# A change to a kernel

A Trainium2 kernel in Tile for eight cores. Each change is traced through the code before it is run; then its result is given, and at the end why.

## The inputs

From the reference program:

~~~python
kernel_name = 'mk_xattn_seq_d2_seqx_r4_de43a6'
~~~

The reference program's inputs, by name, type and shape, before any split over the cores:

~~~text
x: bfloat16 [16, 128, 256]
ctx_768: bfloat16 [16, 128, 192]
L0_xattn_ln1_w: bfloat16 [256]
L0_xattn_ln1_b: bfloat16 [256]
L0_xattn_ln2_w: bfloat16 [192]
L0_xattn_ln2_b: bfloat16 [192]
L0_xattn_ln3_w: bfloat16 [256]
L0_xattn_ln3_b: bfloat16 [256]
L0_xattn_Wq: bfloat16 [256, 256]
L0_xattn_Wkv: bfloat16 [192, 512]
L0_xattn_Wproj: bfloat16 [256, 256]
L0_xattn_bproj: bfloat16 [256]
L0_xattn_W1: bfloat16 [256, 1024]
L0_xattn_b1: bfloat16 [1024]
L0_xattn_W2: bfloat16 [1024, 256]
L0_xattn_b2: bfloat16 [256]
L1_xattn_norm_w: bfloat16 [256]
L1_xattn_wq: bfloat16 [256, 256]
L1_xattn_wkv: bfloat16 [192, 512]
L1_xattn_wout: bfloat16 [256, 256]
~~~

## The kernel

This version passes the check below. Lines that stand in the diff are not repeated here, as marked.

~~~python
import numpy as np
import ml_dtypes
import concourse.tile as tile
import concourse.bass as bass
from concourse import mybir
from concourse.replica_groups import PhysicalAddress, logical_to_physical_core_id
from concourse.kernels.custom_comms.operand import get_peer_info
BF = mybir.dt.bfloat16
F32 = mybir.dt.float32
ACT = mybir.ActivationFunctionType
OP = mybir.AluOpType
AX = mybir.AxisListType
CORES = ("core_a", "core_b", "hbm")
def input_shard_spec():
    return {"x": (CORES, None, None), "ctx_768": (CORES, None, None)}
def _consts():
    p = np.arange(128)
    eye = np.eye(128)
    blk = (p[:, None] // 16 == p[None, :] // 16)
    bf = np.zeros((128, 768), np.float32)
    bf[:, 0:128] = -eye
    bf[:, 128:256] = blk
    bf[:, 256:384] = 1.0
    bf[:, 512:640] = eye
    inv = 1.0 / 10000.0 ** (np.arange(0, 16, 2, dtype=np.float32) / 16)
    d = p % 16
    fr = inv[d % 8][:, None] * np.arange(128, dtype=np.float32)[None, :]
    f32 = np.zeros((128, 258), np.float32)
    f32[:, 0:128] = np.cos(fr)
    f32[:, 128:256] = np.sin(fr) * np.where(d < 8, -1.0, 1.0)[:, None]
    mk = np.stack([(p // 16) % 2 == 0, (p // 16) % 2 == 1], 1).astype(np.float32)
    ind = np.zeros((8, 8, 128), np.float32)
    ind[np.arange(8), np.arange(8), :] = 1.0
    ind4 = np.zeros((4, 2, 128), np.float32)
    ind4[np.arange(4), np.arange(4) % 2, :] = 1.0
    b = ml_dtypes.bfloat16
    return bf.astype(b), f32, np.concatenate([eye, mk], 1).astype(b), ind.reshape(8, 1024).astype(b), ind4.reshape(4, 256).astype(b)
LIMIT = 1e20
SH = 34
def kernel(tc, ins, outs):
    nc = tc.nc
    out = outs[0]
    T, V, S, G = nc.tensor, nc.vector, nc.scalar, nc.gpsimd
    ET = mybir.EngineType
    cbf_np, cf_np, id_np, ind_np, ind4_np = _consts()
    cbf_d = nc.inline_tensor(cbf_np, name="cbf")
    cf_d = nc.inline_tensor(cf_np, name="cf32")
    id_d = nc.inline_tensor(id_np, name="idm")
    ind_d = nc.inline_tensor(ind_np, name="ind8")
    ind4_d = nc.inline_tensor(ind4_np, name="ind4")
    with (
        tc.sbuf_pool(name="w", bufs=1) as wp,
        tc.sbuf_pool(name="a", bufs=1) as ap,
        tc.sbuf_pool(name="r", bufs=2) as rp,
        tc.psum_pool(name="ps", bufs=1) as pp,
    ):
        x = [wp.tile([128, 256], BF, name=f"x{b}") for b in range(2)]
        y = [wp.tile([128, 192], BF, name=f"y{b}") for b in range(2)]
        cbf = wp.tile([128, 768], BF, name="cbf")
        cf = wp.tile([128, 258], F32, name="cf")
        idm = wp.tile([128, 130], BF, name="idm")
        mk = wp.tile([128, 2], F32, name="mk")
        ind = wp.tile([8, 8, 128], BF, name="ind")
        ind4 = wp.tile([4, 2, 128], BF, name="ind4")
        wq0 = wp.tile([128, 2, 256], BF, name="wq0")
        wkv0 = wp.tile([96, 2, 512], BF, name="wkv0")
        wp0 = wp.tile([128, 2, 256], BF, name="wp0")
        w1 = wp.tile([128, 2, 1024], BF, name="w1")
        w2 = wp.tile([128, 8, 256], BF, name="w2")
# ... lines 70 to 132 stand in the diff
        C = range(2)
        mv = [ap.tile([128, 2, 2], F32, name=f"mv{b}") for b in B]
        rs = [ap.tile([128, 2], F32, name=f"rs{b}") for b in B]
        xh = [ap.tile([128, 256], BF, name=f"xh{b}") for b in B]
        yh = [ap.tile([128, 192], BF, name=f"yh{b}") for b in B]
        xnT = [ap.tile([128, 2, 128], BF, name=f"xnT{b}") for b in B]
        ynT = [ap.tile([96, 2, 128], BF, name=f"ynT{b}") for b in B]
# ... lines 140 to 256 stand in the diff
                    mx = rp.tile([128, 4, 4], BF, name="mx")
                    for g in range(4):
                        gs = slice(32 * g, 32 * g + 32)
                        s1 = big([128, 4, 128])
                        for c in C:
# ... lines 262 to 363 stand in the diff
                for c in C:
# ... lines 365 to 431 stand in the diff
        T.matmul(cnt_ps[0:1, :], lhsT=cbf[:, 256:257], rhs=good[:], start=True, stop=True)
        cnt = ap.tile([1, 1], F32, name="cnt")
        V.tensor_reduce(out=cnt[:], in_=cnt_ps[0:1, :], axis=AX.X, op=OP.add)
        cnti = ap.tile([1, 1], mybir.dt.int32, name="cnti")
# ... lines 436 to 442 stand in the diff
            for arm in tc.SwitchCoreId([ET.Pool]):
                me = arm.logical % 8
                rank_pa = lambda r: PhysicalAddress.from_phys(logical_to_physical_core_id(arm.logical - me + r, arm.node_id_4), node_id=arm.node_id_4)
                if me == 0:
                    total = 0
                    for r in range(1, 8):
                        src = rank_pa(r)
                        total += bin(get_peer_info(src, arm.pa).peer_dma_mask).count("1")
                    cc.wait_entry_barrier(synchronizes=[every[:]])
                    cc.wait_inc(recv, total, acquire=[every[:]])
                else:
                    peer = get_peer_info(arm.pa, rank_pa(0))
                    cc.remote_dma(every[:, me, :], mine[:].rearrange("p b c -> p (b c)"), remote_sem=recv, pid=peer.peer_pid, routing_id=peer.peer_routing_id, dma_engine_mask=peer.peer_dma_mask)
        pid = nc.sync.partition_id()
        ov = out.rearrange("(r b) p c -> b p r c", b=2)
        nc.sync.dma_start(out=out[0:2].rearrange("b p c -> p b c"), in_=mine[:], cond=pid == 0)
        for b in range(2):
            nc.sync.dma_start(out=ov[b][:, 1:], in_=every[:].rearrange("p r (b c) -> p b r c", b=2)[:, b, 1:], cond=pid == 0)
~~~

## The check

Each version is built for the chip and then run in the instruction-level simulator with its race detector on. The run must end, and the outputs must be finite and agree with the reference within bounds. A version can fail by a data race, a semaphore race, a deadlock, NaN or inf, wrong values, a read of memory that it has not written, or a refusal by the build. The simulator fills memory that was never written with NaN and refuses most reads of bytes that still belong to an earlier tile. Tile gives a tile its slot at its first write; tiles of one tag take their slots in the order in which the code first writes them, while other ready work may be reordered; a deadlock over slots is found when the kernel is built.

## Change 1, to the kernel above

~~~diff
--- before.py
+++ after.py
@@ -70,63 +70,69 @@
         wq1 = wp.tile([128, 2, 256], BF, name="wq1")
         wkv1 = wp.tile([96, 2, 512], BF, name="wkv1")
         wo1 = wp.tile([128, 2, 256], BF, name="wo1")
-        va = wp.tile([8, 128], BF, name="va")
+        va = [wp.tile([4, 128], BF, name=f"va{i}") for i in range(2)]
         vb = wp.tile([6, 128], BF, name="vb")
         b1r = wp.tile([8, 128], BF, name="b1r")
         b4r = wp.tile([4, 128], BF, name="b4r")
         bpr = wp.tile([1, 256], BF, name="bpr")
         one = wp.tile([1, 128], BF, name="one")
-        cva = wp.tile([128, 8], F32, name="cva")
+        cva = [wp.tile([128, 4], F32, name=f"cva{i}") for i in range(2)]
         cvb = wp.tile([128, 6], F32, name="cvb")
-        S.preload_act_table_set('natural_log_exp_and_others')
-        V.memset(va[:], 0.0)
-        V.memset(one[:], 1.0)
         eps5 = wp.tile([128, 1], F32, name="eps5")
         csh = wp.tile([128, 1], F32, name="csh")
         mhalf = wp.tile([128, 1], F32, name="mhalf")
-        V.memset(mhalf[:], -0.5)
-        V.memset(eps5[:], 1e-5)
-        V.memset(csh[:], 0.5 * SH * float(np.log(2.0)))
+        VX0 = [ap.tile([128, 16, 17], BF, name=f"VX0{b}") for b in range(2)]
+        VX1 = [ap.tile([128, 16, 17], BF, name=f"VX1{b}") for b in range(2)]
         L = "L0_xattn_"
         r2 = lambda n, p: ins[n].rearrange("(r p) -> r p", p=p)
+        V.memset(va[1][:], 0.0)
         nc.sync.dma_start(out=x[0][:], in_=ins["x"][0])
-        nc.scalar.dma_start(out=y[0][:], in_=ins["ctx_768"][0])
-        nc.gpsimd.dma_start(out=idm[:], in_=id_d[:])
-        nc.sync.dma_start(out=va[0:2, :], in_=r2(L + "ln1_w", 128))
-        nc.scalar.dma_start(out=wq0[:], in_=ins[L + "Wq"].rearrange("(c p) n -> p c n", p=128))
-        nc.gpsimd.dma_start(out=va[4:6, 0:96], in_=r2(L + "ln2_w", 96))
-        nc.sync.dma_start(out=va[2:4, :], in_=r2(L + "ln1_b", 128))
-        nc.gpsimd.dma_start(out=va[6:8, 0:96], in_=r2(L + "ln2_b", 96))
+        nc.sync.dma_start(out=y[0][:], in_=ins["ctx_768"][0])
+        nc.scalar.dma_start(out=idm[:], in_=id_d[:])
+        nc.scalar.dma_start(out=va[0][0:2, :], in_=r2(L + "ln1_w", 128))
+        nc.scalar.dma_start(out=va[0][2:4, :], in_=r2(L + "ln1_b", 128))
+        S.preload_act_table_set('natural_log_exp_and_others')
+        nc.gpsimd.dma_start(out=va[1][0:2, 0:96], in_=r2(L + "ln2_w", 96))
+        nc.gpsimd.dma_start(out=va[1][2:4, 0:96], in_=r2(L + "ln2_b", 96))
+        nc.sync.dma_start(out=wq0[:], in_=ins[L + "Wq"].rearrange("(c p) n -> p c n", p=128))
         nc.sync.dma_start(out=wkv0[:], in_=ins[L + "Wkv"].rearrange("(c p) n -> p c n", p=96))
         nc.sync.dma_start(out=x[1][:], in_=ins["x"][1])
         nc.sync.dma_start(out=y[1][:], in_=ins["ctx_768"][1])
-        nc.gpsimd.dma_start(out=bpr[:], in_=ins[L + "bproj"].rearrange("(a n) -> a n", a=1))
         nc.sync.dma_start(out=wkv1[:], in_=ins["L1_xattn_wkv"].rearrange("(c p) n -> p c n", p=96))
         nc.sync.dma_start(out=wp0[:], in_=ins[L + "Wproj"].rearrange("(c p) n -> p c n", p=128))
+        nc.sync.dma_start(out=cf[:], in_=cf_d[:])
+        nc.sync.dma_start(out=cbf[:], in_=cbf_d[:])
+        nc.gpsimd.dma_start(out=bpr[:], in_=ins[L + "bproj"].rearrange("(a n) -> a n", a=1))
+        nc.gpsimd.dma_start(out=vb[0:2, :], in_=r2(L + "ln3_w", 128))
+        nc.gpsimd.dma_start(out=vb[2:4, :], in_=r2(L + "ln3_b", 128))
+        nc.gpsimd.dma_start(out=vb[4:6, :], in_=r2("L1_xattn_norm_w", 128))
         nc.gpsimd.dma_start(out=b4r[0:2, :], in_=r2(L + "bproj", 128))
         nc.gpsimd.dma_start(out=b4r[2:4, :], in_=r2(L + "b2", 128))
         nc.gpsimd.dma_start(out=ind4[:], in_=ind4_d[:].rearrange("p (a b) -> p a b", b=128))
-        nc.gpsimd.dma_start(out=vb[0:2, :], in_=r2(L + "ln3_w", 128))
-        nc.gpsimd.dma_start(out=vb[2:4, :], in_=r2(L + "ln3_b", 128))
-        nc.gpsimd.dma_start(out=vb[4:6, :], in_=r2("L1_xattn_norm_w", 128))
         nc.gpsimd.dma_start(out=b1r[:], in_=r2(L + "b1", 128))
         nc.gpsimd.dma_start(out=ind[:], in_=ind_d[:].rearrange("p (a b) -> p a b", b=128))
-        nc.sync.dma_start(out=cf[:], in_=cf_d[:])
-        nc.sync.dma_start(out=cbf[:], in_=cbf_d[:])
         nc.sync.dma_start(out=w1[:], in_=ins[L + "W1"].rearrange("(c p) n -> p c n", p=128))
         nc.sync.dma_start(out=w2[:], in_=ins[L + "W2"].rearrange("(c p) n -> p c n", p=128))
         nc.sync.dma_start(out=wq1[:], in_=ins["L1_xattn_wq"].rearrange("(c p) n -> p c n", p=128))
         nc.sync.dma_start(out=wo1[:], in_=ins["L1_xattn_wout"].rearrange("(c p) n -> p c n", p=128))
+        for b in range(2):
+            V.memset(VX0[b][:], 1.0)
+            V.memset(VX1[b][:], 1.0)
+        V.memset(one[:], 1.0)
+        V.memset(mhalf[:], -0.5)
+        V.memset(eps5[:], 1e-5)
+        V.memset(csh[:], 0.5 * SH * float(np.log(2.0)))
         ident = idm[:, 0:128]
         nident = cbf[:, 0:128]
         blk = cbf[:, 128:256]
         ones = cbf[:, 256:384]
-        V.tensor_copy(out=mk[:], in_=idm[:, 128:130])
         mask = [mk[:, 0:1], mk[:, 1:2]]
         def misc(shape, dt=F32):
-            return pp.tile(shape, dt, name="misc", tag="misc", bufs=3)
+            return pp.tile(shape, dt, name="misc", tag="misc", bufs=2)
         def big(shape, dt=F32):
             return pp.tile(shape, dt, name="s", tag="s", bufs=4)
+        def kbank(shape, dt=F32):
+            return pp.tile(shape, dt, name="k", tag="k", bufs=1)
         def mm(o, l, r, st, sp):
             T.matmul(o, lhsT=l, rhs=r, start=st, stop=sp, skip_group_check=True)
         B = range(2)
@@ -140,117 +146,171 @@
         yT = ap.tile([96, 2, 256], BF, name="yT")
         QT0 = [ap.tile([128, 2, 128], BF, name=f"QT0{b}") for b in B]
         KM0 = [ap.tile([128, 2, 2, 128], BF, name=f"KM0{b}") for b in B]
-        VX0 = [ap.tile([128, 16, 17], BF, name=f"VX0{b}") for b in B]
-        VX1 = [ap.tile([128, 16, 17], BF, name=f"VX1{b}") for b in B]
-        for b in B:
-            G.memset(VX0[b][:], 1.0)
-            G.memset(VX1[b][:], 1.0)
-        def affine(dst, ps, cv, wi, bi, n):
-            V.tensor_scalar(out=dst[:, 0, :], in0=ps[0:n, 0, :], scalar1=cv[0:n, wi:wi + 1], scalar2=cv[0:n, bi:bi + 1], op0=OP.mult, op1=OP.add)
-            S.activation(out=dst[:, 1, :], in_=ps[0:n, 1, :], func=ACT.Identity, scale=cv[0:n, wi + 1:wi + 2], bias=cv[0:n, bi + 1:bi + 2])
-        def prep_a(b):
-            for i, src in enumerate((x[b], y[b])):
-                st = rp.tile([128, 6], F32, name="st")
-                V.bn_stats(out=st[:], in_=src[:])
-                V.bn_aggr(out=mv[b][:, i, :], in_=st[:])
-                S.activation(out=rs[b][:, i:i + 1], in_=mv[b][:, i, 1:2], func=ACT.Ln, bias=eps5[:], scale=1.0)
-                S.activation(out=rs[b][:, i:i + 1], in_=rs[b][:, i:i + 1], func=ACT.Exp, scale=-0.5)
-            for i, (src, dst) in enumerate(((x[b], xh[b]), (y[b], yh[b]))):
-                V.tensor_scalar(out=dst[:], in0=src[:], scalar1=mv[b][:, i, 0:1], scalar2=rs[b][:, i:i + 1], op0=OP.subtract, op1=OP.mult)
-        def prep_b(b):
-            xt_ps = misc([128, 2, 128], BF)
-            for c in C:
-                T.transpose(xt_ps[:, c, :], xh[b][:, c * 128:(c + 1) * 128], ident)
-            yt_ps = misc([128, 2, 128], BF)
-            for c in C:
-                T.transpose(yt_ps[0:96, c, :], yh[b][:, c * 96:(c + 1) * 96], ident)
-            affine(xnT[b], xt_ps, cva, 0, 2, 128)
-            affine(ynT[b], yt_ps, cva, 4, 6, 96)
-        def prep_c(b):
-            q_ps = big([128, 2, 128])
-            for co in C:
-                for ci in C:
-                    mm(q_ps[:, co, :], wq0[:, ci, co * 128:(co + 1) * 128], xnT[b][:, ci, :], ci == 0, ci == 1)
-            S.copy(out=QT0[b][:], in_=q_ps[:])
-            k_ps = big([128, 2, 128])
-            for co in C:
-                for ci in C:
-                    mm(k_ps[:, co, :], wkv0[:, ci, co * 128:(co + 1) * 128], ynT[b][:, ci, :], ci == 0, ci == 1)
-            V.tensor_scalar(out=KM0[b][:, 0], in0=k_ps[:], scalar1=mask[0], scalar2=None, op0=OP.mult)
-            S.activation(out=KM0[b][:, 1], in_=k_ps[:], func=ACT.Copy, scale=mask[1])
-            v_ps = misc([128, 256])
-            for ci in C:
-                mm(v_ps[:], ynT[b][:, ci, :], wkv0[:, ci, 256:512], ci == 0, ci == 1)
-            V.tensor_copy(out=VX0[b][:, :, 0:16], in_=v_ps[:].rearrange("p (h d) -> p h d", d=16))
-        prep_a(0)
-        va_ps = misc([128, 8], BF)
-        T.transpose(va_ps[:], va[:], idm[0:8, 0:8])
-        V.tensor_copy(out=cva[:], in_=va_ps[:])
-        prep_b(0)
-        prep_c(0)
-        prep_a(1)
-        prep_b(1)
-        prep_c(1)
         wqs = ap.tile([128, 2, 256], BF, name="wqs")
         wqP = ap.tile([128, 2, 256], BF, name="wqP")
         wkP = ap.tile([96, 2, 256], BF, name="wkP")
         h4 = lambda a: a.rearrange("p c (h e d) -> p c h e d", e=2, d=8)
         KM1 = [ap.tile([128, 2, 2, 128], BF, name=f"KM1{b}") for b in B]
-        cosT = cf[:, 0:128].unsqueeze(1)
-        sinT = cf[:, 128:256].unsqueeze(1)
-        def later_a():
-            vb_ps = misc([128, 6], BF)
-            T.transpose(vb_ps[:], vb[:], idm[0:6, 0:6])
-            V.tensor_copy(out=cvb[:], in_=vb_ps[:])
-            yr_ps = misc([128, 2, 256], BF)
-            for b in B:
-                for c in C:
-                    T.transpose(yr_ps[0:96, c, b * 128:(b + 1) * 128], y[b][:, c * 96:(c + 1) * 96], ident)
-            V.tensor_copy(out=yT[:], in_=yr_ps[0:96])
-            for e in C:
-                G.tensor_copy(out=h4(wkP[:])[:, :, :, e, :], in_=h4(wkv1[:, :, 0:256])[:, :, :, 1 - e, :])
+        cosT = cf[:, 0:128].unsqueeze(1).to_broadcast([128, 2, 128])
+        sinT = cf[:, 128:256].unsqueeze(1).to_broadcast([128, 2, 128])
+        mine = ap.tile([128, 2, 256], BF, name='mine')
+        flags = ap.tile([128, 4], F32, name='flags')
+        def affine(dst, ps, cv, wi, bi, n, both):
+            V.tensor_scalar(out=dst[:, 0, :], in0=ps[0:n, 0, :], scalar1=cv[0:n, wi:wi + 1], scalar2=cv[0:n, bi:bi + 1], op0=OP.mult, op1=OP.add)
+            if both:
+                V.tensor_scalar(out=dst[:, 1, :], in0=ps[0:n, 1, :], scalar1=cv[0:n, wi + 1:wi + 2], scalar2=cv[0:n, bi + 1:bi + 2], op0=OP.mult, op1=OP.add)
+            else:
+                S.activation(out=dst[:, 1, :], in_=ps[0:n, 1, :], func=ACT.Identity, scale=cv[0:n, wi + 1:wi + 2], bias=cv[0:n, bi + 1:bi + 2])
+        def stats(b):
+            for i, src in enumerate((x[b], y[b])):
+                st = rp.tile([128, 6], F32, name="st")
+                V.bn_stats(out=st[:], in_=src[:])
+                V.bn_aggr(out=mv[b][:, i, :], in_=st[:])
+        def rstd(b):
+            S.activation(out=rs[b][:], in_=mv[b][:, :, 1], func=ACT.Ln, bias=eps5[:], scale=1.0)
+            S.activation(out=rs[b][:], in_=rs[b][:], func=ACT.Exp, scale=-0.5)
+        def hat(b):
+            for i, (src, dst) in enumerate(((x[b], xh[b]), (y[b], yh[b]))):
+                V.tensor_scalar(out=dst[:], in0=src[:], scalar1=mv[b][:, i, 0:1], scalar2=rs[b][:, i:i + 1], op0=OP.subtract, op1=OP.mult)
+        def cols(i):
+            ps = misc([128, 4], BF)
+            T.transpose(ps[:], va[i][:], idm[0:4, 0:4])
+            V.tensor_copy(out=cva[i][:], in_=ps[:])
+        def xT_t(b):
+            ps = misc([128, 2, 128], BF)
+            for c in C:
+                T.transpose(ps[:, c, :], xh[b][:, c * 128:(c + 1) * 128], ident)
+            return ps
+        def yT_t(b):
+            ps = misc([128, 2, 128], BF)
+            for c in C:
+                T.transpose(ps[0:96, c, :], yh[b][:, c * 96:(c + 1) * 96], ident)
+            return ps
+        def qproj(b, ps):
+            for co in C:
+                for ci in C:
+                    mm(ps[:, co, :], wq0[:, ci, co * 128:(co + 1) * 128], xnT[b][:, ci, :], ci == 0, ci == 1)
+        def kproj(b, ps):
+            for co in C:
+                for ci in C:
+                    mm(ps[:, co, :], wkv0[:, ci, co * 128:(co + 1) * 128], ynT[b][:, ci, :], ci == 0, ci == 1)
+        def vproj(b, ps):
+            for ci in C:
+                mm(ps[:], ynT[b][:, ci, :], wkv0[:, ci, 256:512], ci == 0, ci == 1)
+        def kmask(b, ps):
+            V.tensor_scalar(out=KM0[b][:, 0], in0=ps[:], scalar1=mask[0], scalar2=None, op0=OP.mult)
+            S.activation(out=KM0[b][:, 1], in_=ps[:], func=ACT.Copy, scale=mask[1])
+        def vx(dst, ps):
+            V.tensor_copy(out=dst[:, :, 0:16], in_=ps[:].rearrange("p (h d) -> p h d", d=16))
+        KQ = [{} for b in B]
+        def k1_mm(b):
+            o = KQ[b]
+            bs = slice(b * 128, (b + 1) * 128)
+            o["u"] = kbank([128, 2, 2, 128])
+            for e, w in enumerate((wkv1, wkP)):
+                for co in C:
+                    for ci in C:
+                        mm(o["u"][:, e, co, :], w[:, ci, co * 128:(co + 1) * 128], yT[:, ci, bs], ci == 0, ci == 1)
+        def k1_sq(b):
+            o = KQ[b]
+            o["sq"] = rp.tile([128, 2, 128], BF, name="sq")
+            S.activation(out=o["sq"][:], in_=o["u"][:, 0], func=ACT.Square)
+        def k1_t1(b):
+            o = KQ[b]
+            o["t1"] = rp.tile([128, 2, 128], BF, name="t1")
+            V.tensor_tensor(out=o["t1"][:], in0=o["u"][:, 0], in1=cosT, op=OP.mult)
+        def k1_t2(b):
+            o = KQ[b]
+            o["t2"] = rp.tile([128, 2, 128], BF, name="t2")
+            V.tensor_tensor(out=o["t2"][:], in0=o["u"][:, 1], in1=sinT, op=OP.mult)
+        def k1_add(b):
+            o = KQ[b]
+            o["t"] = rp.tile([128, 2, 128], BF, name="t")
+            G.tensor_tensor(out=o["t"][:], in0=o["t1"][:], in1=o["t2"][:], op=OP.add)
+        def k1_ss(b):
+            o = KQ[b]
+            o["ss"] = kbank([128, 2, 128])
+            mm(o["ss"][:], blk, o["sq"][:], True, True)
+        def k1_max(b):
+            o = KQ[b]
+            o["sc"] = rp.tile([128, 2, 128], F32, name="sc")
+            V.tensor_scalar(out=o["sc"][:], in0=o["ss"][:], scalar1=1e-24, scalar2=None, op0=OP.max)
+        def k1_norm(b):
+            o = KQ[b]
+            S.activation(out=o["sc"][:], in_=o["sc"][:], func=ACT.Ln, scale=float(2.0 ** SH))
+            o["l"] = rp.tile([128, 2, 128], BF, name="lk")
+            S.activation(out=o["l"][:], in_=o["sc"][:], func=ACT.Exp, scale=-0.5, bias=csh[:])
+        def k1_mask(b):
+            o = KQ[b]
+            G.tensor_tensor(out=o["t"][:], in0=o["t"][:], in1=o["l"][:], op=OP.mult)
+            for j in C:
+                G.tensor_scalar(out=KM1[b][:, j], in0=o["t"][:], scalar1=mask[j], scalar2=None, op0=OP.mult)
+        def v1(b):
+            ps = misc([128, 256])
+            for ci in C:
+                mm(ps[:], yT[:, ci, b * 128:(b + 1) * 128], wkv1[:, ci, 256:512], ci == 0, ci == 1)
+            vx(VX1[b], ps)
+        def cols_b():
+            ps = misc([128, 6], BF)
+            T.transpose(ps[:], vb[:], idm[0:6, 0:6])
+            V.tensor_copy(out=cvb[:], in_=ps[:])
         def fold_q():
             for c in C:
                 G.tensor_scalar(out=wqs[:, c, :], in0=wq1[:, c, :], scalar1=cvb[:, 4 + c:5 + c], scalar2=None, op0=OP.mult)
             for e in C:
                 G.tensor_copy(out=h4(wqP[:])[:, :, :, e, :], in_=h4(wqs[:])[:, :, :, 1 - e, :])
-        def v1(b):
-            v_ps = misc([128, 256])
-            for ci in C:
-                mm(v_ps[:], yT[:, ci, b * 128:(b + 1) * 128], wkv1[:, ci, 256:512], ci == 0, ci == 1)
-            V.tensor_copy(out=VX1[b][:, :, 0:16], in_=v_ps[:].rearrange("p (h d) -> p h d", d=16))
-        def k1(b):
-            bs = slice(b * 128, (b + 1) * 128)
-            u = misc([128, 2, 128])
-            uP = misc([128, 2, 128])
-            for t, w in ((u, wkv1), (uP, wkP)):
-                for co in C:
-                    for ci in C:
-                        mm(t[:, co, :], w[:, ci, co * 128:(co + 1) * 128], yT[:, ci, bs], ci == 0, ci == 1)
-            sq = rp.tile([128, 2, 128], BF, name="sq")
-            S.activation(out=sq[:], in_=u[:], func=ACT.Square)
-            t1 = rp.tile([128, 2, 128], BF, name="t1")
-            t2 = rp.tile([128, 2, 128], BF, name="t2")
-            V.tensor_tensor(out=t1[:], in0=u[:], in1=cosT.to_broadcast([128, 2, 128]), op=OP.mult)
-            V.tensor_tensor(out=t2[:], in0=uP[:], in1=sinT.to_broadcast([128, 2, 128]), op=OP.mult)
-            G.tensor_tensor(out=t1[:], in0=t1[:], in1=t2[:], op=OP.add)
-            ss = misc([128, 2, 128])
-            mm(ss[:], blk, sq[:], True, True)
-            sc = rp.tile([128, 2, 128], F32, name="sc")
-            V.tensor_scalar(out=sc[:], in0=ss[:], scalar1=1e-24, scalar2=None, op0=OP.max)
-            S.activation(out=sc[:], in_=sc[:], func=ACT.Ln, scale=float(2.0 ** SH))
-            l = rp.tile([128, 2, 128], BF, name="l")
-            S.activation(out=l[:], in_=sc[:], func=ACT.Exp, scale=-0.5, bias=csh[:])
-            for j in C:
-                V.scalar_tensor_tensor(out=KM1[b][:, j], in0=t1[:], scalar=mask[j], in1=l[:], op0=OP.mult, op1=OP.mult)
-        mine = ap.tile([128, 2, 256], BF, name='mine')
-        flags = ap.tile([128, 4], F32, name='flags')
         class Batch:
             pass
+        def prep():
+            stats(0)
+            rstd(0)
+            V.tensor_copy(out=mk[:], in_=idm[:, 128:130])
+            cols(0)
+            hat(0)
+            xt0 = xT_t(0)
+            affine(xnT[0], xt0, cva[0], 0, 2, 128, False)
+            cols(1)
+            yt0 = yT_t(0)
+            yr = kbank([128, 2, 256], BF)
+            for b in B:
+                for c in C:
+                    T.transpose(yr[0:96, c, b * 128:(b + 1) * 128], y[b][:, c * 96:(c + 1) * 96], ident)
+            affine(ynT[0], yt0, cva[1], 0, 2, 96, False)
+            q0 = big([128, 2, 128])
+            qproj(0, q0)
+            S.copy(out=QT0[0][:], in_=q0[:])
+            k0 = big([128, 2, 128])
+            kproj(0, k0)
+            stats(1)
+            rstd(1)
+            kmask(0, k0)
+            S.copy(out=yT[:], in_=yr[0:96])
+            v0 = misc([128, 256])
+            vproj(0, v0)
+            hat(1)
+            vx(VX0[0], v0)
+            for e in C:
+                G.tensor_copy(out=h4(wkP[:])[:, :, :, e, :], in_=h4(wkv1[:, :, 0:256])[:, :, :, 1 - e, :])
+        def prep1():
+            xt1 = xT_t(1)
+            affine(xnT[1], xt1, cva[0], 0, 2, 128, True)
+            yt1 = yT_t(1)
+            affine(ynT[1], yt1, cva[1], 0, 2, 96, True)
+            q1 = kbank([128, 2, 128])
+            qproj(1, q1)
+            V.tensor_copy(out=QT0[1][:], in_=q1[:])
+            k1 = misc([128, 2, 128])
+            kproj(1, k1)
+            kmask(1, k1)
+        def prep2():
+            v1_ = misc([128, 256])
+            vproj(1, v1_)
+            vx(VX0[1], v1_)
         def layers(safe):
+            first = not safe
             accT = pp.tile([128, 2, 2, 128], F32, name="accT", tag="accT", bufs=1)
             st = [Batch() for b in B]
-            def scores(b, QT, KM, scale):
+            def scores(b, QT, KM):
                 o = st[b]
                 mx = None
                 if safe:
@@ -262,102 +322,116 @@
                             for j in C:
                                 mm(s1[:, 2 * c + j, :], QT[gs, c, :], KM[gs, j, c, :], True, True)
                         V.tensor_reduce(out=mx[:, g, :], in_=s1[:], axis=AX.X, op=OP.max)
-                o.PT = []
-                tiles = [big([128, 4, 128]) for g in range(4)]
+                o.S = [big([128, 4, 128]) for g in range(4)]
                 for c in C:
                     for j in C:
                         for g in range(4):
                             gs = slice(32 * g, 32 * g + 32)
                             i = 2 * c + j
-                            mm(tiles[g][:, i, :], KM[gs, j, c, :], QT[gs, c, :], True, not safe)
+                            mm(o.S[g][:, i, :], KM[gs, j, c, :], QT[gs, c, :], True, not safe)
                             if safe:
-                                mm(tiles[g][:, i, :], mx[:, g, i:i + 1].to_broadcast([128, 128]), nident, False, True)
-                for g in range(4):
+                                mm(o.S[g][:, i, :], mx[:, g, i:i + 1].to_broadcast([128, 128]), nident, False, True)
+                o.PT = []
+            def exps(b, scale, gs):
+                o = st[b]
+                for g in gs:
                     pt = rp.tile([128, 4, 128], BF, name="pt", tag="pt", bufs=8)
-                    S.activation(out=pt[:], in_=tiles[g][:], func=ACT.Exp, scale=scale)
+                    S.activation(out=pt[:], in_=o.S[g][:], func=ACT.Exp, scale=scale)
                     o.PT.append(pt)
-            def pv(b, VX, fl):
-                o = st[b]
-                o_ps = misc([128, 16, 17])
+            def pv(b, VX):
+                o = st[b]
+                o.o = misc([128, 16, 17])
                 for g in range(4):
                     for c in C:
                         for j in C:
                             h = 8 * c + 2 * g + j
-                            mm(o_ps[:, h, :], o.PT[g][:, 2 * c + j, :], VX[:, h, :], True, True)
+                            mm(o.o[:, h, :], o.PT[g][:, 2 * c + j, :], VX[:, h, :], True, True)
+            def onorm(b, fl):
+                o = st[b]
                 rc = rp.tile([128, 16], F32, name="rc")
-                V.reciprocal(out=rc[:], in_=o_ps[:, :, 16])
-                on = rp.tile([128, 256], BF, name="on")
-                V.tensor_tensor(out=on[:].rearrange("p (h d) -> p h d", d=16), in0=o_ps[:, :, 0:16], in1=rc[:].unsqueeze(2).to_broadcast([128, 16, 16]), op=OP.mult)
+                V.reciprocal(out=rc[:], in_=o.o[:, :, 16])
+                o.on = rp.tile([128, 256], BF, name="on")
+                V.tensor_tensor(out=o.on[:].rearrange("p (h d) -> p h d", d=16), in0=o.o[:, :, 0:16], in1=rc[:].unsqueeze(2).to_broadcast([128, 16, 16]), op=OP.mult)
                 if not safe:
                     jk = rp.tile([128, 16], F32, name="jk")
-                    V.scalar_tensor_tensor(out=jk[:], in0=rc[:], scalar=1.0, in1=o_ps[:, :, 16], op0=OP.mult, op1=OP.max, accum_out=fl)
+                    V.scalar_tensor_tensor(out=jk[:], in0=rc[:], scalar=1.0, in1=o.o[:, :, 16], op0=OP.mult, op1=OP.max, accum_out=fl)
+            def otr(b):
+                o = st[b]
                 ot_ps = misc([128, 2, 128], BF)
                 for c in C:
-                    T.transpose(ot_ps[:, c, :], on[:, c * 128:(c + 1) * 128], ident)
+                    T.transpose(ot_ps[:, c, :], o.on[:, c * 128:(c + 1) * 128], ident)
                 o.OT = rp.tile([128, 2, 128], BF, name="OT")
                 V.tensor_copy(out=o.OT[:], in_=ot_ps[:])
             def proj(b):
                 o = st[b]
-                acc = misc([128, 256])
-                mm(acc[:], ident, x[b][:], True, False)
-                mm(acc[:], one[:], bpr[:], False, False)
-                for c in C:
-                    mm(acc[:], o.OT[:, c, :], wp0[:, c, :], False, c == 1)
-                o.acc = acc
-            def projT(b):
-                o = st[b]
+                o.acc = misc([128, 256])
+                mm(o.acc[:], ident, x[b][:], True, False)
+                mm(o.acc[:], one[:], bpr[:], False, False)
+                for c in C:
+                    mm(o.acc[:], o.OT[:, c, :], wp0[:, c, :], False, c == 1)
+            def projT_x(b):
                 if b == 0:
                     mm(accT[:], b4r[:], ind4[:].unsqueeze(1).to_broadcast([4, 2, 2, 128]), True, False)
                 for co in C:
-                    cs = slice(co * 128, (co + 1) * 128)
-                    mm(accT[:, b, co, :], x[b][:, cs], ident, False, False)
+                    mm(accT[:, b, co, :], x[b][:, co * 128:(co + 1) * 128], ident, False, False)
+            def projT(b):
+                o = st[b]
+                for co in C:
                     for ci in C:
-                        mm(accT[:, b, co, :], wp0[:, ci, cs], o.OT[:, ci, :], False, False)
-            def ln3(b):
-                o = st[b]
-                acc = o.acc
+                        mm(accT[:, b, co, :], wp0[:, ci, co * 128:(co + 1) * 128], o.OT[:, ci, :], False, False)
+            def ln3_a(b):
+                o = st[b]
                 st3 = rp.tile([128, 6], F32, name="st3")
-                mv3 = rp.tile([128, 2], F32, name="mv3")
-                rs3 = rp.tile([128, 1], F32, name="rs3")
-                V.bn_stats(out=st3[:], in_=acc[:])
-                V.bn_aggr(out=mv3[:], in_=st3[:])
-                V.tensor_scalar(out=rs3[:], in0=mv3[:, 1:2], scalar1=1e-5, scalar2=None, op0=OP.add)
-                G.tensor_tensor(out=rs3[:], in0=rs3[:], in1=mhalf[:], op=OP.pow)
+                o.mv3 = rp.tile([128, 2], F32, name="mv3")
+                o.rs3 = rp.tile([128, 1], F32, name="rs3")
+                V.bn_stats(out=st3[:], in_=o.acc[:])
+                V.bn_aggr(out=o.mv3[:], in_=st3[:])
+                V.tensor_scalar(out=o.rs3[:], in0=o.mv3[:, 1:2], scalar1=1e-5, scalar2=None, op0=OP.add)
+                G.tensor_tensor(out=o.rs3[:], in0=o.rs3[:], in1=mhalf[:], op=OP.pow)
+            def ln3_b(b, both):
+                o = st[b]
                 h3 = rp.tile([128, 256], BF, name="h3")
-                V.tensor_scalar(out=h3[:], in0=acc[:], scalar1=mv3[:, 0:1], scalar2=rs3[:], op0=OP.subtract, op1=OP.mult)
+                V.tensor_scalar(out=h3[:], in0=o.acc[:], scalar1=o.mv3[:, 0:1], scalar2=o.rs3[:], op0=OP.subtract, op1=OP.mult)
                 ht_ps = misc([128, 2, 128], BF)
                 for c in C:
                     T.transpose(ht_ps[:, c, :], h3[:, c * 128:(c + 1) * 128], ident)
                 o.h3T = rp.tile([128, 2, 128], BF, name="h3T")
-                affine(o.h3T, ht_ps, cvb, 0, 2, 128)
-            def ffn1(b):
+                affine(o.h3T, ht_ps, cvb, 0, 2, 128, both)
+            def f_bias(b):
                 o = st[b]
                 o.hT = rp.tile([128, 8, 128], BF, name="hT")
+                o.f = [big([128, 4, 128]) for q in C]
                 for q in C:
-                    f_ps = big([128, 4, 128])
-                    mm(f_ps[:], b1r[:], ind[:, 4 * q:4 * q + 4, :], True, False)
-                    for k in range(4):
-                        n = 4 * q + k
-                        for ci in C:
-                            mm(f_ps[:, k, :], w1[:, ci, n * 128:(n + 1) * 128], o.h3T[:, ci, :], False, ci == 1)
-                    S.activation(out=o.hT[:, 4 * q:4 * q + 4, :], in_=f_ps[:], func=ACT.Gelu)
-            def ffn2(b):
-                o = st[b]
-                for n in range(8):
+                    mm(o.f[q][:], b1r[:], ind[:, 4 * q:4 * q + 4, :], True, False)
+            def ffn1(b, q):
+                o = st[b]
+                for k in range(4):
+                    n = 4 * q + k
+                    for ci in C:
+                        mm(o.f[q][:, k, :], w1[:, ci, n * 128:(n + 1) * 128], o.h3T[:, ci, :], False, ci == 1)
+                S.activation(out=o.hT[:, 4 * q:4 * q + 4, :], in_=o.f[q][:], func=ACT.Gelu)
+            def ffn2(b, q):
+                o = st[b]
+                for n in range(4 * q, 4 * q + 4):
                     for co in C:
                         mm(accT[:, b, co, :], w2[:, n, co * 128:(co + 1) * 128], o.hT[:, n, :], False, n == 7)
+            def x2(b):
+                o = st[b]
                 o.x2T = rp.tile([128, 2, 128], BF, name="x2T")
                 V.tensor_copy(out=o.x2T[:], in_=accT[:, b])
-            def qn_a(b):
-                o = st[b]
-                o.u = misc([128, 2, 128])
-                o.uP = misc([128, 2, 128])
-                for t, w in ((o.u, wqs), (o.uP, wqP)):
+            def q_u(b):
+                o = st[b]
+                o.u = big([128, 2, 2, 128])
+                for e, w in enumerate((wqs, wqP)):
                     for co in C:
                         for ci in C:
-                            mm(t[:, co, :], w[:, ci, co * 128:(co + 1) * 128], o.x2T[:, ci, :], ci == 0, ci == 1)
+                            mm(o.u[:, e, co, :], w[:, ci, co * 128:(co + 1) * 128], o.x2T[:, ci, :], ci == 0, ci == 1)
+            def q_sq(b):
+                o = st[b]
                 o.sq = rp.tile([128, 2, 128], BF, name="sq")
-                S.activation(out=o.sq[:], in_=o.u[:], func=ACT.Square)
+                S.activation(out=o.sq[:], in_=o.u[:, 0], func=ACT.Square)
+            def q_ms(b):
+                o = st[b]
                 sx = rp.tile([128, 2, 128], BF, name="sx")
                 G.tensor_tensor(out=sx[:], in0=o.x2T[:], in1=o.x2T[:], op=OP.mult)
                 ms = misc([128, 128])
@@ -365,67 +439,132 @@
                     mm(ms[:], ones, sx[:, c, :], c == 0, c == 1)
                 o.bnd = rp.tile([128, 128], F32, name="bnd")
                 V.tensor_scalar(out=o.bnd[:], in0=ms[:], scalar1=1e-24 / 256, scalar2=1e-29, op0=OP.mult, op1=OP.add)
-            def qn_b(b):
-                o = st[b]
-                ss = misc([128, 2, 128])
-                mm(ss[:], blk, o.sq[:], True, True)
-                t1 = rp.tile([128, 2, 128], BF, name="t1")
-                t2 = rp.tile([128, 2, 128], BF, name="t2")
-                V.tensor_tensor(out=t1[:], in0=o.u[:], in1=cosT.to_broadcast([128, 2, 128]), op=OP.mult)
-                V.tensor_tensor(out=t2[:], in0=o.uP[:], in1=sinT.to_broadcast([128, 2, 128]), op=OP.mult)
-                sc = rp.tile([128, 2, 128], F32, name="sc")
-                V.tensor_tensor(out=sc[:], in0=ss[:], in1=o.bnd[:].unsqueeze(1).to_broadcast([128, 2, 128]), op=OP.max)
-                V.tensor_tensor(out=t1[:], in0=t1[:], in1=t2[:], op=OP.add)
-                S.activation(out=sc[:], in_=sc[:], func=ACT.Ln, scale=float(2.0 ** SH))
+            def q_t(b):
+                o = st[b]
+                o.t1 = rp.tile([128, 2, 128], BF, name="t1")
+                o.t2 = rp.tile([128, 2, 128], BF, name="t2")
+                V.tensor_tensor(out=o.t1[:], in0=o.u[:, 0], in1=cosT, op=OP.mult)
+                V.tensor_tensor(out=o.t2[:], in0=o.u[:, 1], in1=sinT, op=OP.mult)
+            def q_ss(b):
+                o = st[b]
+                o.ss = misc([128, 2, 128])
+                mm(o.ss[:], blk, o.sq[:], True, True)
+            def q_max(b):
+                o = st[b]
+                o.sc = rp.tile([128, 2, 128], F32, name="sc")
+                V.tensor_tensor(out=o.sc[:], in0=o.ss[:], in1=o.bnd[:].unsqueeze(1).to_broadcast([128, 2, 128]), op=OP.max)
+                V.tensor_tensor(out=o.t1[:], in0=o.t1[:], in1=o.t2[:], op=OP.add)
+            def q_norm(b):
+                o = st[b]
+                S.activation(out=o.sc[:], in_=o.sc[:], func=ACT.Ln, scale=float(2.0 ** SH))
                 l = rp.tile([128, 2, 128], BF, name="l")
-                S.activation(out=l[:], in_=sc[:], func=ACT.Exp, scale=-0.5, bias=csh[:])
+                S.activation(out=l[:], in_=o.sc[:], func=ACT.Exp, scale=-0.5, bias=csh[:])
                 o.QT1 = rp.tile([128, 2, 128], BF, name="QT1")
-                V.tensor_tensor(out=o.QT1[:], in0=t1[:], in1=l[:], op=OP.mult)
+                V.tensor_tensor(out=o.QT1[:], in0=o.t1[:], in1=l[:], op=OP.mult)
+            def fin_x(b):
+                o = st[b]
+                o.fin = misc([128, 256])
+                for c in C:
+                    mm(o.fin[:], o.x2T[:, c, :], cbf[:, 512 - 128 * c:768 - 128 * c], c == 0, False)
             def fin(b):
                 o = st[b]
-                f = misc([128, 256])
-                for c in C:
-                    mm(f[:], o.x2T[:, c, :], cbf[:, 512 - 128 * c:768 - 128 * c], c == 0, False)
-                for c in C:
-                    mm(f[:], o.OT[:, c, :], wo1[:, c, :], False, c == 1)
-                V.tensor_copy(out=mine[:, b, :], in_=f[:])
-            with tc.manual_schedule(engines={ET.Activation}):
-                scores(0, QT0[0], KM0[0], 0.25)
-                scores(1, QT0[1], KM0[1], 0.25)
-                pv(0, VX0[0], flags[:, 0:1])
-                proj(0)
-                if not safe:
-                    later_a()
-                    k1(0)
-                projT(0)
-                pv(1, VX0[1], flags[:, 1:2])
-                proj(1)
-                if not safe:
-                    k1(1)
-                projT(1)
-                S.preload_act_table_set('gelu_and_others')
-                ln3(0)
-                ln3(1)
-                ffn1(0)
-                ffn2(0)
-                ffn1(1)
-                S.preload_act_table_set('natural_log_exp_and_others')
-                if not safe:
-                    fold_q()
-                    v1(0)
-                    v1(1)
-                qn_a(0)
-                ffn2(1)
-                qn_b(0)
-                scores(0, st[0].QT1, KM1[0], 4.0)
-                qn_a(1)
-                qn_b(1)
-                scores(1, st[1].QT1, KM1[1], 4.0)
-                pv(0, VX1[0], flags[:, 2:3])
-                fin(0)
-                pv(1, VX1[1], flags[:, 3:4])
-                fin(1)
-        layers(False)
+                for c in C:
+                    mm(o.fin[:], o.OT[:, c, :], wo1[:, c, :], False, c == 1)
+                V.tensor_copy(out=mine[:, b, :], in_=o.fin[:])
+            def side(f, *a):
+                if first:
+                    f(*a)
+            scores(0, QT0[0], KM0[0])
+            exps(0, 0.25, range(4))
+            side(prep1)
+            pv(0, VX0[0])
+            scores(1, QT0[1], KM0[1])
+            side(prep2)
+            onorm(0, flags[:, 0:1])
+            exps(1, 0.25, (0, 1))
+            otr(0)
+            side(k1_mm, 0)
+            side(k1_sq, 0)
+            side(cols_b)
+            exps(1, 0.25, (2, 3))
+            proj(0)
+            side(k1_t1, 0)
+            side(k1_t2, 0)
+            side(k1_add, 0)
+            side(k1_ss, 0)
+            ln3_a(0)
+            side(k1_max, 0)
+            projT_x(0)
+            projT_x(1)
+            projT(0)
+            side(k1_mm, 1)
+            side(k1_sq, 1)
+            side(k1_norm, 0)
+            pv(1, VX0[1])
+            ln3_b(0, True)
+            onorm(1, flags[:, 1:2])
+            side(k1_t1, 1)
+            side(k1_ss, 1)
+            otr(1)
+            side(k1_t2, 1)
+            side(k1_max, 1)
+            side(k1_norm, 1)
+            side(k1_add, 1)
+            S.preload_act_table_set('gelu_and_others')
+            f_bias(0)
+            ffn1(0, 0)
+            proj(1)
+            ln3_a(1)
+            projT(1)
+            ffn1(0, 1)
+            ffn2(0, 0)
+            side(fold_q)
+            ln3_b(1, False)
+            ffn2(0, 1)
+            x2(0)
+            f_bias(1)
+            ffn1(1, 0)
+            q_u(0)
+            q_sq(0)
+            ffn1(1, 1)
+            S.preload_act_table_set('natural_log_exp_and_others')
+            q_ms(0)
+            q_ss(0)
+            q_t(0)
+            q_max(0)
+            q_norm(0)
+            side(k1_mask, 0)
+            side(k1_mask, 1)
+            ffn2(1, 0)
+            ffn2(1, 1)
+            x2(1)
+            side(v1, 0)
+            side(v1, 1)
+            q_u(1)
+            q_sq(1)
+            scores(0, st[0].QT1, KM1[0])
+            q_ms(1)
+            q_ss(1)
+            q_t(1)
+            q_max(1)
+            exps(0, 4.0, (0, 1))
+            q_norm(1)
+            exps(0, 4.0, (2, 3))
+            scores(1, st[1].QT1, KM1[1])
+            pv(0, VX1[0])
+            onorm(0, flags[:, 2:3])
+            exps(1, 4.0, range(4))
+            otr(0)
+            fin_x(0)
+            fin(0)
+            pv(1, VX1[1])
+            onorm(1, flags[:, 3:4])
+            fin_x(1)
+            otr(1)
+            fin(1)
+        with tc.manual_schedule():
+            prep()
+            layers(False)
         good = ap.tile([128, 4], BF, name="good")
         V.tensor_scalar(out=good[:], in0=flags[:], scalar1=LIMIT, scalar2=None, op0=OP.is_le)
         cnt_ps = misc([128, 4])
@@ -436,7 +575,8 @@
         V.tensor_copy(out=cnti[:], in_=cnt[:])
         reg = nc.values_load(cnti[:], engines=[ET.PE, ET.DVE, ET.Activation, ET.Pool], min_val=0, max_val=512)
         with tc.If(reg < 512):
-            layers(True)
+            with tc.manual_schedule():
+                layers(True)
         every = ap.tile([128, 8, 512], BF, name="every")
         with tc.collective(replica_groups=[list(range(8))], shared_outs=[every[:]], sems=1) as cc:
             (recv,) = cc.sems
~~~

### Trace

1. The diff, hunk by hunk.
   - Constants: `va`/`cva` are split into two 4-row tiles. DMAs move between queues. `VX0`/`VX1` are memset on V, and the `mk` copy moves into `prep`.
   - PSUM tags: `misc` goes from 3 to 2 buffers, `s` stays at 4, and new `k` has 1 (`kbank`). `accT` keeps 1.
   - Prep and K1 work: cut into small functions. `u` and `uP` become one `kbank([128, 2, 2, 128])`, and `ss` is also a `kbank`.
   - Layer helpers: `scores` is split from `exps`, and `pv` from `onorm` and `otr`. `q_u` takes one `big([128, 2, 2, 128])`.
   - Order: a new interleaved call list. `with tc.manual_schedule():` names no engine, where it used to say `engines={ET.Activation}`.
   - The safe pass is wrapped in `manual_schedule()` too.

2. PSUM count. 2 misc + 4 s + 1 k + 1 accT = 8 banks. The largest tile is [128,2,2,128] fp32 = 512 × 4 = 2048 bytes, one bank. The Trainium skill's PSUM page gives 8 banks of 2 KiB per partition, so the pools fit exactly.

3. Constants: are all bytes written before their reads? `va[0]` rows 0:2 and 2:4 come from two DMAs. `va[1]` is memset to 0.0 before its DMAs fill columns 0:96, so columns 96:128 hold zeros. `mk` is copied in `prep` before `kmask` reads `mask`. `yT` is copied before `k1_mm`, and `wkP` is written on G in `prep`. `cvb` is written by `cols_b` before `ln3_b` and `fold_q`. No unwritten read appears.

4. Operand rules. G touches `t1`, `t2`, `t`, `l`, `KM1`, `sx` and `rs3`, all in SBUF. Each V instruction reading PSUM takes one PSUM tensor: `u[:,0]` with `cosT`, or `ss` with `bnd`. BF transposes write unit-step even runs. These are legal.

5. `misc` with two slots. In `prep`, `cols(0)`, `xt0`, `cols(1)`, `yt0` and `v0` are each consumed before the second following allocation. In `layers`, `pv(0)` holds `o.o` while `prep2` takes `v1_`, so two are live. `vx` frees one and `onorm(0)` the other. Then `proj(0)` holds `acc`. `pv(1)` makes two. `ln3_b(0)` reads `acc` into `h3` before allocating `ht_ps`, so the slot is free by then. At the end `fin_x(1)` and `otr(1)` make two. Two slots suffice in this order.

6. `k` with one slot, b=0. `yr` is read by `S.copy(out=yT...)` before `q1`, and `q1` is copied to `QT0[1]` before `k1_mm(0)`. Then `u(0)` is read by `k1_sq`, `k1_t1` and `k1_t2`, and only afterwards does `k1_ss(0)` write `ss`. `k1_max(0)` reads `ss` before `k1_mm(1)`. This first trip closes.

7. `k` with one slot, b=1. The order is `side(k1_t1, 1)`, `side(k1_ss, 1)`, `otr(1)`, `side(k1_t2, 1)`. Is `u(1)` free when `ss(1)` is first written? `k1_t2` holds `in0=o["u"][:, 1]`, a read of `u(1)` that stands after `k1_ss(1)`. The slot can pass to `ss(1)` only after every accessor of `u(1)`, that V instruction included.

8. Can V reach `k1_t2(1)` early? With every engine kept in written order, V has, after `k1_t1(1)`, the `otr(1)` copy `V.tensor_copy(out=o.OT[:], in_=ot_ps[:])`, then `k1_t2(1)`. That copy needs the transposes `T.transpose(ot_ps[:, c, :], ...)`. On PE those stand behind `mm(o["ss"][:], blk, o["sq"][:], True, True)`. So the PE `ss` matmul waits for the `u(1)` slot, hence for V `k1_t2`; V `k1_t2` waits behind the V `OT` copy; that waits for PE transposes behind the `ss` matmul. The cycle is closed. No other slot helps, since `k` has `bufs=1`.

9. `s` with four slots, second attention. Before it, `f` tiles of both batches are consumed by Gelu and `u(0)` by `q_t(0)`. Then `q_u(1)` takes one slot for `u(1)`. `scores(0, st[0].QT1, KM1[0])` follows and asks for four: its inner loop over g writes tiles 0, 1, 2, 3 in its first four matmuls. Three slots are free, so tile 3 waits for `u(1)`.

10. Who releases `u(1)`? `q_sq(1)` on S and `q_t(1)` on V. On V, `q_t(1)` stands behind the `bnd` operation of `q_ms(1)`, which reads `ms`. The `ms` matmuls stand on PE after all of `scores(0)`. So PE tile 3 waits for V `q_t(1)`, V waits for `ms`, and `ms` waits behind tile 3 on PE. This is a second cycle of the same kind, and the safe pass repeats it.

11. Does anything depend on the scope of `manual_schedule()`? Its default is not printed. The former call restricted it to Activation by an argument, and dropping that argument reads as all engines in written order. If V were instead free to reorder, `k1_t2(1)` could run before the `OT` copy and both cycles could open. The written interleaving only makes sense with all engines fixed.

12. SBUF tags in `rp` with two buffers. `t1`: k1 b=0 and b=1 are both released by `k1_add` before `q_t(0)`. `t` and `lk` hold two until `k1_mask`, with no third. `sc`: each pair is consumed by its norm before the next. `pt` with 8 holds two batches of four. No further cycle is there.

13. Weighing. The operands and constants hold up, and the PSUM total is exact. The single `k` bank is requested for `ss(1)` before the last read of `u(1)`, with an intervening PE-to-V dependence, and the four `s` banks are over-asked in the second attention. With engines in written order both are certain on every schedule, and the first met is the `k` slot. The build is expected to report a deadlock over slots; the residual doubt is the unprinted default of `manual_schedule()`.

Verdict before the run: it deadlocks (chance of passing: 10 in 100).

### Result

The version deadlocked.

~~~text
concourse.bass_interp.DeadlockException: Deadlock detected!
Tile k_471 (needed by I-472, InstMatmult from kernel.py::137) is waiting for a slot of tag 'k' (without tag= or offset=, a tile's tag is its name) of pool 'ps' (bufs=1); all of that tag's slots are held by k_424.
If the tiles on a line above must be live at the same time, raise bufs= for their tag or give some of them another tag.
Core 0, ins I-474, InstMatmult from kernel.py::362 deadlocked waiting for instruction I-472, InstMatmult from kernel.py::137 to start in instruction I-474
Core 0, ins I-475, InstMatmult from kernel.py::362 deadlocked waiting for instruction I-474, InstMatmult from kernel.py::362 to start in instruction I-475
Core 0, ins I-477, InstTensorCopy from kernel.py::364 deadlocked waiting for instruction I-475, InstMatmult from kernel.py::362 to complete in instruction I-477
Core 0, ins I-477, InstTensorCopy from kernel.py::364 deadlocked waiting for instruction I-474, InstMatmult from kernel.py::362 to complete in instruction I-477
Core 0, ins I-479, InstTensorTensor from kernel.py::225 deadlocked waiting for instruction I-477, InstTensorCopy from kernel.py::364 to start in instruction I-479
Core 0, ins I-481, InstTensorScalarPtr from kernel.py::237 deadlocked waiting for instruction I-472, InstMatmult from kernel.py::137 to complete in instruction I-481
Core 0, ins I-481, InstTensorScalarPtr from kernel.py::237 deadlocked waiting for instruction I-479, InstTensorTensor from kernel.py::225 to start in instruction I-481
Core 0, ins I-482, InstActivation from kernel.py::240 deadlocked waiting for instruction I-481, InstTensorScalarPtr from kernel.py::237 to complete in instruction I-482
Core 0, ins I-484, InstActivation from kernel.py::242 deadlocked waiting for instruction I-482, InstActivation from kernel.py::240 to complete in instruction I-484
Core 0, ins I-486, InstTensorTensor from kernel.py::229 deadlocked waiting for instructi
~~~

## Trying a fix

Step 8's cycle: k_471 is `ss(1)`, k_424 `u(1)`; I-472 waits for I-479 (`k1_t2`), behind copy I-477, behind transposes I-474 and I-475. The tail is cut. `k1_t2(1)` must precede `k1_ss(1)`; for step 10's cycle, `scores(0)` must follow `q_t(1)`. One bank stays.

~~~diff
--- before.py
+++ after.py
@@ -505,7 +505,7 @@
             onorm(1, flags[:, 1:2])
             side(k1_t1, 1)
+            side(k1_t2, 1)
             side(k1_ss, 1)
             otr(1)
-            side(k1_t2, 1)
             side(k1_max, 1)
             side(k1_norm, 1)
@@ -543,8 +543,8 @@
             q_u(1)
             q_sq(1)
-            scores(0, st[0].QT1, KM1[0])
             q_ms(1)
             q_ss(1)
             q_t(1)
+            scores(0, st[0].QT1, KM1[0])
             q_max(1)
             exps(0, 4.0, (0, 1))
~~~

V can now finish `k1_t2(1)` using only earlier PE results, so `ss(1)` gets the bank. The `ms` matmuls precede the four score tiles, so `q_t(1)` can release `u(1)` in both passes. PSUM stays at eight banks. In written order the two `misc` slots, at most `ms` and `ss` there, and the `rp` tags still close. The remaining risk is a wrong value or race that the deadlock hid in the large rewrite. Chance of passing: 87 in 100.

The patched version passed the check.

The pass confirms that the patched order closes under the build and that the deadlock hid no wrong value or race that the check finds; it was not run on a chip. The patch cures the fault for the check, with all tags and buffer counts kept. It puts `scores(0)` behind `q_t(1)` and `k1_t2(1)` ahead of `k1_ss(1)` and `otr(1)`. The two orders that the try says "must" hold are stricter than needed. By the printed code it is enough that `k1_t2(1)` stands before the `otr(1)` copy on V, and that the `ms` matmuls of `q_ms(1)` stand before `scores(0)` on PE. No run tried those weaker orders, or either hunk alone.

## Why change 1 failed

The rule: a slot of a tag passes on only after every reader of the old tile. With all engines in written order, no such reader may stand behind work that waits for the new tile's first write. It follows from Tile's slot releases and each engine's order.

Before the change, `u`, `uP` and `ss` had three `misc` slots, both products stood before the `ss` matmul, and only Activation was held in written order. In the second attention, `u` and `uP` took no `s` slot.

The same rule covers the four `s` slots there: one `u` plus four score tiles need five. No run reported that cycle.

On a chip. The build stops while the instructions are being ordered, so no program exists and nothing reaches a chip.

The trace in hindsight. The forecast was right, and steps 7 and 8 decided it: they name the matmul, transposes, copy and multiply that the message lists. One detail of step 1 is wrong: the `va` tiles have four rows, but the `cva` tiles are `[128, 4]`, 128 rows of four columns; nothing later rests on it. Step 11 left open the unprinted default of `manual_schedule()`. The message settles it for this stretch, since V and PE instructions there wait for earlier ones of their own engine to start. Step 13's order of faults is borne out: the `k` slot came first. The second fault, steps 9 and 10, recounts as one `u(1)` plus four score tiles against `bufs=4`; no run shows it. The patched version does not have it, because `scores(0)` of the second attention follows `q_t(1)`.

To carry over. When a manually ordered kernel reuses a slot of a tag, find every reader of the old tile. A reader may be written after the new tile's first write, but it must not itself wait for that write, stand behind it on the same engine, or stand behind work that waits for that write or for anything after it on its engine.
